# A change to a kernel

A Trainium2 kernel in raw Bass. Each change is traced through the code before it is run; then its result is given, and at the end why.

## The inputs

From the reference program:

~~~python
kernel_name = 'mk_flamingo_gated_d2_seqx_r2_84a324'
~~~

The reference program's inputs, by name, type and shape:

~~~text
x: float32 [8, 512, 512]
fside_BxSxS_0: float32 [8, 512, 512]
ctx_1024: float32 [8, 77, 512]
g_xattn: float32 [2]
g_ffn: float32 [2]
L0_xattn_Wq: float32 [512, 512]
L0_xattn_Wk: float32 [512, 512]
L0_xattn_Wv: float32 [512, 512]
L0_xattn_Wlq: float32 [512, 512]
L0_xattn_Wlk: float32 [512, 512]
L0_xattn_Wo: float32 [512, 512]
L0_xattn_bo: float32 [512]
L0_ffn_w1: float32 [2048, 512]
L0_ffn_conv_w: float32 [2048, 1, 3]
L0_ffn_conv_b: float32 [2048]
L0_ffn_w2: float32 [512, 2048]
L1_xattn_Wq: float32 [512, 512]
L1_xattn_bq: float32 [512]
L1_xattn_Wk: float32 [512, 512]
L1_xattn_bk: float32 [512]
L1_xattn_Wv: float32 [512, 512]
L1_xattn_bv: float32 [512]
L1_xattn_Wo: float32 [512, 512]
L1_xattn_bo: float32 [512]
L1_ffn_wf: float32 [512, 512]
L1_ffn_uf: float32 [512, 512]
L1_ffn_bf: float32 [512]
L1_ffn_wi: float32 [512, 512]
L1_ffn_ui: float32 [512, 512]
L1_ffn_bi: float32 [512]
L1_ffn_wc: float32 [512, 512]
L1_ffn_uc: float32 [512, 512]
L1_ffn_bc: float32 [512]
L1_ffn_wo: float32 [512, 512]
L1_ffn_uo: float32 [512, 512]
L1_ffn_bo: float32 [512]
L1_ffn_in_c: float32 [512]
~~~

## The kernel

This version passes the check below. Parts that the changes do not touch are left out, as marked.

~~~python
import concourse.bass as bass
from concourse import mybir
from contextlib import ExitStack
F32 = mybir.dt.float32
F32R = mybir.dt.float32r
BF16 = mybir.dt.bfloat16
FP16 = mybir.dt.float16
I8 = mybir.dt.int8
ALU = mybir.AluOpType
ACT = mybir.ActivationFunctionType
AX = mybir.AxisListType.X
P = 128
B = 8
S = 512
D = 512
T = S // P
C = D // P
H = 16
DH = D // H
HG = P // DH
G = 77
# ... lines 22 to 30 left out
    def __init__(self, sem, turn, per, base=0):
        self.sem, self.turn, self.per, self.base, self.done = sem, turn, per, base, 0
# ... lines 33 to 42 left out
    for sem in sems:
        eng.sem_inc(sem, 1)
class Pass:
    def __init__(self, nc, name):
        self.nc, self.name, self.stack, self.sems = nc, name, ExitStack(), []
# ... lines 48 to 55 left out
    def sb(self, name, shape, dt=F32):
        return self.stack.enter_context(self.nc.sbuf_tensor(f"{self.name}_{name}", shape, dt))
    def ps(self, name, shape):
        return self.stack.enter_context(self.nc.psum_tensor(f"{self.name}_{name}", shape, F32))
    def sem(self, name):
        self.sems.append(self.nc.alloc_semaphore(f"{self.name}_{name}"))
        return self.sems[-1]
# ... lines 63 to 73 left out
def make_identity(pool, ident, sem):
    pool.memset(ident, 0.0).then_inc(sem, 1)
    pool.wait_ge(sem, 1)
    pool.affine_select(out=ident, in_=ident, compare_op=ALU.not_equal, fill=1.0, base=0,
                       pattern=[[-1, P]], channel_multiplier=1).then_inc(sem, 1)
# ... lines 79 to 96 left out
    def wait(self, eng, n=None):
        eng.wait_ge(self.lo_done, len(self.names) if n is None else n)
def context_pass(nc, ctx, Wlq, Wlk, Wk, Wv, bk, bv, w1, w2, wep_s, k1_s, v1_s, t1_s, t2_s, undo_s, next_wq, next_wk, x, f, WA, WB, XROW, FROW, ident, stored):
    N = B * G
    NT = -(-N // P)
    RING = 6
# ... lines 103 to 111 left out
    with Pass(nc, "ctx") as ps:
        W = {"lq": WA, "lk": WB, "v": WA, "k": [ps.sb(f"k{h}", [P, C, D], F32R) for h in "hl"], "next_q": WA, "next_k": WB}
        ones = ps.sb("ones", [P, P])
# ... lines 115 to 117 left out
        X = ps.sb("x", [P, NT, D])
        XT = [ps.sb(f"xt{h}", [P, C, N], F32R) for h in "hl"]
        RQS = ps.sb("rq", [P, SLOTS, D])
        RQ = [RQS[:, i, :] for i in range(SLOTS)]
        E = [ps.sb(f"e{i}", [P, C, HG, DH]) for i in range(2)]
# ... lines 123 to 138 left out
        ln = LayerNorm(ps, XROW, XROW)
        shift = ps.sb("shift", [P, T])
        s_row, s_rown, s_frow, s_rows, s_norm = (ps.sem(n) for n in ("row", "rown", "frow", "rows", "norm"))
        s_x, s_const, s_ident, s_masks = (ps.sem(n) for n in ("x", "const", "ident", "masks"))
# ... lines 143 to 148 left out
        s_store = ps.sem("store")
# ... lines 150 to 447 left out
class LayerNorm:
    DVE_N = 3 * T + 1
    def __init__(self, ps, X, XN):
        self.X, self.XN = X, XN
# ... lines 452 to 457 left out
    def pool_setup(self, pool):
        pool.memset(self.power[:], -0.5).then_inc(self.s_power, 1)
        pool.memset(self.mv[:, :, 2:3], EPS).then_inc(self.s_power, 1)
        pool.wait_ge(self.s_power, 2)
# ... lines 462 to 481 left out
    def scale(self, dve, b, me):
        dve.wait_ge(self.s_rstd, b + 1)
# ... lines 484 to 490 stand in the diff
    HEAD = [("s", 0), ("m", 1, 2)]
# ... lines 492 to 523 left out
    LATE = [(kind, -1, B) for kind in ("av", "sum", "bs", "bo")]
# ... lines 525 to 563 left out
    with Pass(nc, "att") as ps:
        W = {"q": W_QO[0], "k": W_QO[1], "v": [ps.sb(f"wv{h}", [P, C, D], F32R) for h in "hl"]}
        ones = ps.sb("ones", [P, DH])
        share = ps.sb("share", [P, P], F32R)
        XT = [ps.sb(f"xt{h}", [P, C, S], F32R) for h in "hl"]
# ... lines 569 to 579 left out
        O = ps.sb("o", [P, T, P])
# ... lines 581 to 583 left out
        ln = LayerNorm(ps, X, X)
        shift = ps.sb("shift", [P, T])
        E = [ps.sb(f"num{k}", [P, HG, S]) for k in range(T)]
        ES = ps.sb("es", [P, HG, S])
        w = Weights(ps, [(Wv, W["v"][0][:], W["v"][1][:])], [E[T - 1][:]])
        ROWS_N = 2 * T + 2
        s_norm = ps.sem("norm")
# ... lines 591 to 597 stand in the diff
        high = {n: ps.sem(f"high_{n}") for n in ("x", "f", "e", "k")}
        s_sn, s_max, s_st, s_exp, s_pv, s_sum = (ps.sem(n) for n in ("sn", "max", "st", "exp", "pv", "sum"))
# ... lines 600 to 610 left out
        def heads(j):
            return slice(DH * j, DH * j + DH)
# ... lines 613 to 626 left out
        def _(sp):
            def rows(a, b):
                return a[bass.ds(b, 1), :, :].rearrange("o (t p) d -> p (o t) d", p=P)
            def load_x(b):
                sp.dma_start(X[:], rows(x, b)).then_inc(s_x, 16)
            def load_f(b):
                sp.dma_start(F[:], rows(f, b)).then_inc(s_f, 16)
# ... lines 634 to 636 left out
            def store(b, c):
                sp.wait_ge(taken["bo"], b * C + c + 1)
                sp.dma_start(o_s[bass.ds(b, 1), :, c * P:c * P + P].rearrange("o (t p) n -> p (o t) n", p=P),
                             O[:]).then_inc(s_store, 16)
# ... lines 641 to 656 left out
            sp.sem_inc(s_x, 16)
            sp.sem_inc(s_f, 16)
            for c in range(C):
                load_routers(0, c)
            sp.wait_ge(s_ones, 1)
            for row in (0, DH):
                sp.dma_start(OT[row:row + 1, :], lead.bo.rearrange("(o n) -> o n", o=1)).then_inc(s_bias, 16)
            sp.dma_start(lead.TG[:], lead.g.partition_broadcast(P)).then_inc(s_gate, 16)
            sp.dma_start(lead.TGX[:], lead.gx.partition_broadcast(P)).then_inc(s_gate, 16)
# ... lines 666 to 673 left out
            sp.dma_start(lead.undo[:], lead.undo_s).then_inc(s_undo, 16)
            turn(0, first=True)
            sp.dma_start(lead.CW[:].rearrange("p (i k) -> p i k", k=3),
                         lead.conv_w.rearrange("(i p) o k -> p i (o k)", p=P)).then_inc(s_conv, 16)
# ... lines 678 to 685 left out
            sp.wait_ge(made["f"], QUADS)
            sp.dma_start(F[:], kxn(lead.Wo)).then_inc(s_nextw, 16)
            sp.wait_ge(made["x"], QUADS)
            sp.dma_start(X[:], rows(x, 0)).then_inc(s_nextx, 16)
            sp.wait_ge(made["k"], QUADS)
            sp.wait_ge(s_store, C * 16)
            sp.dma_start(f32(W_QO[1][1][:]), rows(o_s, 0)).then_inc(s_nexto, 16)
            turn(B - 1)
# ... lines 694 to 703 stand in the diff
            pool.memset(ones[:], 1.0).then_inc(s_ones, 1)
# ... lines 705 to 714 stand in the diff
                    ln.pool_power(pool, turn + 2)
# ... lines 716 to 722 stand in the diff
            clock(pool, step, lambda: ln.pool_power(pool, 1), lambda: ln.pool_power(pool, B))
        @block.tensor
        def _(pe):
            def job(task, inner={}):
# ... lines 727 to 732 left out
                if kind in ("x", "f"):
                    if kind == "x":
                        pe.wait_ge(s_norm, (turn + rel // C) * T + T)
                    else:
                        pe.wait_ge(s_f, (turn + rel // C) * 16 + 16)
# ... lines 738 to 762 left out
                elif kind == "av":
                    pe.wait_ge(s_exp, n * T + T)
                    pe.wait_ge(taken["v"], (turn + rel // C) * C + C)
                    for k in range(T):
                        for j in range(HG):
                            if HG * k + j in inner:
                                for_maximum(turn, *inner[HG * k + j])
                            last = pe.matmul(out[heads(j), :], V[:, k, c * P + DH * j:c * P + DH * j + DH], E[k][:, j, :],
                                             start=(k == 0), stop=(k == T - 1))
# ... lines 772 to 780 stand in the diff
                    for t in range(T):
                        last = pe.transpose(out[:, t * P:t * P + P], src[:, t * P:t * P + P], ident[:])
                last.then_inc(made[kind], 1)
            def scores(turn, i, k):
# ... lines 785 to 787 left out
                wait_some(pe, s_exp, n * T + k)
# ... lines 789 to 798 left out
            def for_maximum(turn, rel, m):
# ... lines 800 to 803 left out
                if m == WIDE_MAX:
                    wait_some(pe, s_exp, n * T - T)
# ... lines 806 to 816 left out
            def first_rows(t):
                if t == 0:
                    pe.wait_ge(s_ones, 8)
                    pe.wait_ge(s_bolo, 1)
                    pe.wait_ge(s_nextlo, 2)
                    pe.wait_ge(s_max, QUADS * N_MAX)
# ... lines 823 to 856 left out
        def _(act):
            act.sem_inc(s_norm, T)
            def job(task):
                kind, rel, turn = task
                n, c = turn * C + rel, rel % C
                src = bank(task)
                if kind in ("v", "bs", "bo"):
                    return
                act.wait_ge(made[kind], n + 1)
                if kind == "x":
                    wait_some(act, made["q"], (turn + rel // C) * C)
                    act.activation(XT[0][:, c, :], src, ACT.Copy).then_inc(high["x"], 1)
                elif kind == "f":
                    wait_some(act, made["k"], (turn + rel // C) * C)
                    wait_some(act, made["v"], (turn + rel // C) * C)
                    act.activation(FT[0][:, c, :], src, ACT.Copy).then_inc(high["f"], 1)
                elif kind == "q":
                    wait_some(act, made["e"], n - 1)
                    act.activation(QF[c % 2][:], src, ACT.Copy).then_inc(taken["q"], 1)
                elif kind in ("e", "k"):
                    wait_some(act, s_st, (n - 3) * T)
                    own = {"e": QT, "k": KT}[kind][0][c]
                    act.activation(own[:], src, ACT.Copy).then_inc(high[kind], 1)
                elif kind == "nm":
                    wait_some(act, s_st, (n - 1) * T)
                    act.activation(NM[c % 2][0:TOP, :], src[0:TOP, :], ACT.Copy).then_inc(taken["nm"], 1)
                elif kind == "av":
                    wait_some(act, made["bo"], n)
                    if isinstance(n, int) and n == 0:
                        act.wait_ge(s_bolo, 1)
                    act.activation(OT[:], src, ACT.Copy).then_inc(taken["av"], 1)
                else:
                    wait_some(act, made["bs"], n)
                    act.activation(ST[:], src, ACT.Copy).then_inc(taken["sum"], 1)
# ... lines 891 to 943 left out
        def _(dve):
            dve.sem_inc(s_dve, ROWS_N)
            dve.sem_inc(ln.s_var, 1)
            def job(task):
                kind, rel, turn = task
                n, c = turn * C + rel, rel % C
                src = bank(task)
                if kind in ("x", "f"):
                    halves = {"x": XT, "f": FT}[kind]
                    dve.wait_ge(high[kind], n + 1)
                    dve.tensor_tensor(halves[1][:, c, :], src, f32(halves[0][:, c, :]),
                                      ALU.subtract).then_inc(taken[kind], 1)
                elif kind in ("e", "k"):
                    own = {"e": QT, "k": KT}[kind]
                    dve.wait_ge(high[kind], n + 1)
                    dve.tensor_tensor(own[1][c][:], src, f32(own[0][c][:]), ALU.subtract).then_inc(taken[kind], 1)
                elif kind == "v":
                    dve.wait_ge(made["v"], n + 1)
                    wait_some(dve, made["av"], turn * C)
                    dve.tensor_copy(V[:, c, :], src).then_inc(taken["v"], 1)
                elif kind == "bs":
                    dve.wait_ge(made["bs"], n + 1)
                    wait_some(dve, taken["bo"], n)
                    dve.reciprocal(RD[:], src.rearrange("p (t j r) -> p t j r", t=T, j=HG)[:, :, :, 0]
                                   ).then_inc(taken["bs"], 1)
                elif kind == "bo":
                    dve.wait_ge(made["bo"], n + 1)
                    dve.wait_ge(taken["bs"], n + 1)
                    wait_some(dve, s_store, n * 16)
                    dve.tensor_tensor(O[:].rearrange("p t (j r) -> p t j r", j=HG),
                                      src.rearrange("p (t j r) -> p t j r", t=T, j=HG),
                                      RD[:].unsqueeze(3).broadcast_to([P, T, HG, DH]), ALU.mult).then_inc(taken["bo"], 1)
# ... lines 976 to 1028 left out
            def ahead():
                dve.wait_ge(s_ones, 3)
# ... lines 1031 to 1040 left out
                low = slice(DH, DH + 1)
                dve.wait_ge(s_bohi, 1)
# ... lines 1043 to 1055 stand in the diff
            def following(i):
                if i == 1:
                    dve.wait_ge(s_nexthi, 1)
                    dve.tensor_tensor(W_QO[0][1][:], F[:], f32(W_QO[0][0][:]), ALU.subtract).then_inc(s_nextlo, 1)
# ... lines 1060 to 1064 left out
def quantising_columns(dve, me, A, R, Q, F, undone):
# ... lines 1066 to 1068 left out
    me.inc(dve.tensor_scalar(F[:], R[:], undone, None, ALU.mult))
    me.join(dve)
    me.inc(dve.tensor_scalar(Q[:], Q[:], 127.0, None, ALU.mult))
class Lead:
    ROWS_N = LayerNorm.DVE_N + 5 + T + 1
# ... lines 1074 to 1079 stand in the diff
        self.XQ = tile("rows_whole", [P, T, D], BF16)
        self.A1, self.R1, self.Q1, self.F1 = (tile(f"row_{n}", [P, T]) for n in ("max", "floor", "scale", "undo"))
    def row_maxima(self, dve, XN, me):
        me.join(dve)
        me.inc(dve.tensor_reduce(self.A1[:], XN[:], AX, ALU.max, apply_absolute_value=True))
    def quantised_rows(self, dve, XN, me, first_factors_read=None, rows_read=None):
# ... lines 1086 to 1095 left out
        me.inc(dve.tensor_scalar(self.XQ[:], XN[:], ROUND, 127.0, ALU.subtract, ALU.min))
def row_broadcast(pe, out, columns, ident):
    for t in range(T):
# ... lines 1099 to 1105 stand in the diff
        W1 = ps.sb("w1", [P, C, HID], BF16)
        W2 = ps.sb("w2", [P, HT, D], BF16)
# ... lines 1108 to 1118 stand in the diff
        FB = ps.sb("fb", [P, S])
        QB = ps.sb("qb", [P, S])
        HS = [ps.sb(f"hs{i}", [P, HG, S + 2]) for i in range(2)]
# ... lines 1122 to 1127 stand in the diff
        c_ps = ps.ps("c", [P, HG, 512])
        a_ps = ps.ps("a", [P, 512])
        b_ps = ps.ps("b", [P, 512])
# ... lines 1131 to 1137 stand in the diff
        s_h, s_hs, s_go, s_conv, s_silu, s_abs, s_max, s_am = (
            ps.sem(n) for n in ("h", "hs", "go", "conv", "silu", "abs", "max", "am"))
        s_amT, s_scaled, s_quant, s_y, s_out = (ps.sem(n) for n in ("amT", "scaled", "quant", "y", "out"))
        ROWS_N = lead.ROWS_N
        RAW = W1[:].bitcast(F32).rearrange("p k n -> p (k n)")
        raw = [RAW[:, D * C * i:D * C * i + D * C].rearrange("p (k n) -> p k n", k=C) for i in range(2)]
# ... lines 1144 to 1156 left out
        def _(sp):
            sp.sem_inc(s_o, 16)
            sp.sem_inc(s_x, 16)
            def load_first(group):
                own = slice(HG * P * group, HG * P * group + HG * P)
                sp.dma_start(W1[:, :, own], w1.rearrange("p (k n) -> p k n", k=C)[:, :, own]).then_inc(s_w1[group], 16)
            load_first(0)
            sp.wait_ge(s_x1, T)
            sp.dma_start(f32(OL[:]), batch_rows(o_s, 1)).then_inc(s_o, 16)
            for group in range(1, GROUPS):
                load_first(group)
            def store(b):
                for t in range(T):
                    sp.wait_ge(s_out, b * T + t + 1)
                    sp.dma_start(batch_rows(x2_s, b)[:, t, :], XR[:, t, :]).then_inc(s_store, 16)
            def turn(b, back, front, after):
                if front:
                    sp.wait_ge(s_xm, b + 1)
                    sp.dma_start(X[:], batch_rows(x, b + 1)).then_inc(s_x, 16)
                if not back:
                    sp.dma_start(W2[:].rearrange("p k n -> p (k n)"), w2).then_inc(s_w2, 16)
                if after:
                    sp.wait_ge(s_x1, (b + 2) * T)
                    sp.dma_start(f32(OL[:]), batch_rows(o_s, b + 2)).then_inc(s_o, 16)
                if back:
# ... lines 1182 to 1187 stand in the diff
            sp.wait_ge(s_xm, B)
            sp.wait_ge(s_store, T * 16)
            sp.dma_start(X[:], batch_rows(x2_s, 0)).then_inc(s_nextx, 16)
            turn(B - 1, True, False, False)
            sp.wait_ge(s_h, B * PAIRS)
# ... lines 1193 to 1215 stand in the diff
                    pe.wait_ge(s_olo, a + 1)
# ... lines 1217 to 1242 left out
            def first_factors(a):
                pe.wait_ge(s_xqt, a * C + 3)
                row_broadcast(pe, b_ps[:], F1, ident[:]).then_inc(s_row1, 1)
# ... lines 1246 to 1351 left out
                second(B - 1, t, False)
# ... lines 1353 to 1359 stand in the diff
            def laid_out(a):
# ... lines 1361 to 1396 left out
            def handed_on(b, back):
                if back:
                    if not known(b, 2):
                        act.wait_ge(s_store, (b - 1) * T * 16)
                    act.wait_ge(s_xm, b)
                    act.activation(XR[:], XM[:], ACT.Copy).then_inc(s_xr, 1)
                    act.wait_ge(s_xr, b)
                act.wait_ge(s_rows, (b + 1) * ROWS_N)
                act.activation(XM[:], X[:], ACT.Copy).then_inc(s_xm, 1)
# ... lines 1406 to 1436 left out
            act.wait_ge(s_store, (B - 1) * T * 16)
            act.wait_ge(s_xm, B)
            act.activation(XR[:], XM[:], ACT.Copy).then_inc(s_xr, 1)
# ... lines 1440 to 1442 left out
            for i, weights in enumerate((WO, O)):
# ... lines 1444 to 1446 left out
        def _(dve):
            dve.sem_inc(s_olo, 1)
# ... lines 1449 to 1455 stand in the diff
                              CW[:].unsqueeze(2).broadcast_to([P, HT * 3, DH]), ALU.mult).then_inc(s_dg, 1)
            dve.tensor_scalar(undo[:, 1:2], undo[:, 1:2], TG[:, 0:1], None, ALU.mult).then_inc(s_undo2, 1)
            dve.wait_ge(s_undo2, 1)
            def row_tile(a, t, me):
                if t == 0:
                    dve.wait_ge(s_x, a * 16 + 16)
# ... lines 1462 to 1580 left out
            for i, weights in enumerate((WO, O)):
                out_rows(B - 1, i, False)
                dve.wait_ge(s_nexthi, i + 1)
# ... lines 1584 to 1590 stand in the diff
            [("att", 1, 0), ("q", 1, 1), ("q", 2, 1)]]
# ... lines 1592 to 1596 left out
    LATE = [("att", 2, B - 1), ("att", 3, B - 1)] + [("out", t, B - 1) for t in range(T)]
# ... lines 1598 to 1611 left out
    def former(turn, job):
        at, shift = place(turn, job)
        if at < 2:
            return None
        kind, i, b = SEQUENCE[at - 2]
# ... lines 1617 to 1623 stand in the diff
        XR = ps.sb("xr", [P, T, D])
        XT = [ps.sb(f"xt{h}", [P, C, S], F32R) for h in "hl"]
# ... lines 1626 to 1631 left out
        E = [ps.sb(f"e{i}", [P, HG * T, G]) for i in range(2)]
# ... lines 1633 to 1637 left out
        pt_ps = [ps.ps(f"pt{i}", [P, 512]) for i in range(2)]
# ... lines 1639 to 1646 stand in the diff
        s_xhi, s_ahi, s_bo = (ps.sem(n) for n in ("xhi", "ahi", "bo_added"))
        s_s, s_neg, s_sub, s_exp, s_sum, s_rd, s_nrm = (
            ps.sem(n) for n in ("s", "neg", "sub", "exp", "sum", "rd", "nrm"))
        s_pt, s_pte = ps.sem("pt"), ps.sem("pte")
        STAGE = ps.sb("stage", [P, C, D])
# ... lines 1652 to 1677 left out
        def _(sp):
            start_at_one(sp, s_store)
            sp.dma_start(BO[:], bo.partition_broadcast(P)).then_inc(s_cols, 16)
            sp.dma_start(TG[:], g.partition_broadcast(P)).then_inc(s_cols, 16)
            sp.dma_start(BQ[:], bq.rearrange("(c p) -> p c", p=P), allow_slow_non_contiguous=True).then_inc(s_cols, 16)
            def rows(a, b):
                return a[bass.ds(b, 1), :, :].rearrange("o (t p) d -> p (o t) d", p=P)
            def load_x(b):
                sp.dma_start(X[:], rows(x2_s, b)).then_inc(s_x, 16)
# ... lines 1687 to 1690 left out
            def load_values(b):
                sp.dma_start(V[:].rearrange("r c j n -> r (c j n)"),
                             v1_s[bass.ds(b, 1), :, :].rearrange("o r n -> r (o n)")).then_inc(s_v, 16)
            def store(b):
                sp.wait_ge(taken["out"], b * T + T)
                sp.dma_start(rows(x3_s, b), XR[:]).then_inc(s_store, 16)
            def turn(b, first, last):
# ... lines 1698 to 1706 left out
                if not first:
                    store(b - 1)
                    sp.wait_ge(s_store, b * 16 + 1)
                    sp.dma_start(XR[:], rows(x2_s, b)).then_inc(s_xr, 16)
            sp.sem_inc(s_x, 16)
            load_x(1)
            load_keys(0, 0)
# ... lines 1714 to 1719 stand in the diff
            with sp.Fori(0, B - 3) as i:
                sp.wait_ge(s_dve, (i + 3) * ln.DVE_N)
# ... lines 1722 to 1724 left out
            sp.wait_ge(s_dve, B * ln.DVE_N)
            sp.wait_ge(s_store, 17)
            sp.dma_start(X[:], rows(x3_s, 0)).then_inc(s_nextx, 16)
            turn(B - 1, False, True)
# ... lines 1729 to 1742 stand in the diff
            def bias_added(b):
                pool.wait_ge(s_xr, b * 16 + 16)
                pool.tensor_tensor(XR[:], XR[:], BO[:].unsqueeze(1).broadcast_to([P, T, D]),
                                   ALU.add).then_inc(s_bo, 1)
            def group(b, c):
                last = isinstance(b, int) and b >= B - 2
# ... lines 1749 to 1756 left out
                if c == 3 and isinstance(b, int) and b == B - 1:
# ... lines 1758 to 1760 left out
                if c == 3 and isinstance(b, int) and b == B - 1:
                    ln.pool_power(pool, B)
# ... lines 1763 to 1769 stand in the diff
                earlier = former(turn, task)
                if earlier:
                    pe.wait_ge(taken[earlier[0]], earlier[2] * C + earlier[1] + 1)
                if kind == "x":
                    pe.wait_ge(s_dve, (b + 1) * ln.DVE_N)
                    for t in range(T):
                        last = pe.transpose(out[:, t * P:t * P + P], XN[:, t, i * P:i * P + P], ident[:])
                elif kind == "q":
                    pe.wait_ge(taken["x"], b * C + C)
                    last = split3(nc, out, lambda h, k: W["q"][h][:, k, i * P:i * P + P],
                                  lambda h, k: XT[h][:, k, :], range(C))
                elif kind == "out":
                    pe.wait_ge(taken["att"], b * C + C)
                    last = split3(nc, out, lambda h, k: AT[h][:, k, i * P:i * P + P],
                                  lambda h, k: W["o"][h][:, k, :], range(C))
                else:
                    pe.wait_ge(s_pte, b * H + HG * i + HG)
                    pe.wait_ge(s_v, b * 16 + 16)
                    for j in range(HG):
                        last = pe.matmul(out[DH * j:DH * j + DH, :], V[:, i, j, :], PT[i % 2][j][:],
                                         start=True, stop=True)
                last.then_inc(made[kind], 1)
# ... lines 1792 to 1833 left out
        def _(act):
            def gates():
                act.wait_ge(s_cols, 48)
                act.activation(TG[:], TG[:], ACT.Tanh).then_inc(s_act0, 1)
            def job(turn, task):
                kind, i, b = task
                if kind == "out":
                    return
                src = bank(turn, task)
                act.wait_ge(made[kind], b * C + i + 1)
                if kind == "x":
                    wait_some(act, made["q"], b * C)
                    act.activation(XT[0][:, i, :], src, ACT.Copy).then_inc(s_xhi, 1)
                elif kind == "q":
                    if isinstance(b, int) and b == 0:
                        act.wait_ge(s_cols, 48)
                    else:
                        act.wait_ge(s_s, quad(b - 1, i) + 1)
                    act.activation(QT[:, i, :], src, ACT.Identity, bias=BQ[:, i:i + 1]).then_inc(taken["q"], 1)
                else:
                    wait_some(act, made["out"], b * C)
                    act.activation(AT[0][:, i, :], src, ACT.Copy).then_inc(s_ahi, 1)
# ... lines 1856 to 1859 left out
            def next_load(n):
                if n:
                    act.wait_ge(s_nextlo, n)
                act.dma_start(STAGE[:], kxn(next_w[n])).then_inc(s_nextw, 16)
            def next_high(n):
                act.wait_ge(s_nextw, n * 16 + 16)
                act.activation(NEXT[n][0][:], STAGE[:], ACT.Copy).then_inc(s_nexthi, 1)
            def exponentials(b, c):
                act.wait_ge(s_sub, quad(b, c) + 1)
                wait_some(act, s_nrm, quad(b, c) - 1)
                act.activation(E[c % 2][:], SM[c % 2][:].rearrange("p j t g -> p (j t) g"), ACT.Exp,
                               scale=SCALE).then_inc(s_exp, 1)
            def group(b, c):
# ... lines 1873 to 1882 left out
                at = (b - B + 2) * C + c if isinstance(b, int) else -1
# ... lines 1884 to 1887 left out
            def ahead():
# ... lines 1889 to 1894 stand in the diff
                for task in LATE:
                    job(B, task)
            clock(act, group, ahead, late)
        @block.vector
        def _(dve):
            dve.sem_inc(s_dve, ln.DVE_N)
            dve.sem_inc(ln.s_var, 1)
            def job(turn, task):
                kind, i, b = task
                src = bank(turn, task)
                if kind == "out":
                    dve.wait_ge(s_bo, b + 1)
                    dve.wait_ge(made["out"], b * C + i + 1)
                    dve.scalar_tensor_tensor(XR[:, i, :], src, TG[:, 1:2], XR[:, i, :],
                                             ALU.mult, ALU.add).then_inc(taken["out"], 1)
                elif kind != "q":
                    halves, high = {"x": (XT, s_xhi), "att": (AT, s_ahi)}[kind]
                    dve.wait_ge(high, b * C + i + 1)
                    dve.tensor_tensor(halves[1][:, i, :], src, f32(halves[0][:, i, :]),
                                      ALU.subtract).then_inc(taken[kind], 1)
            def minus_max(b, c):
# ... lines 1916 to 1919 left out
                wait_some(dve, s_exp, i - 1)
                dve.tensor_tensor(SM[c % 2][:], s_v4, MX[c % 2][:].unsqueeze(3).broadcast_to([P, HG, T, G]),
                                  ALU.add).then_inc(s_sub, 1)
            def sums(b, c):
                i = quad(b, c)
                dve.wait_ge(s_exp, i + 1)
                wait_some(dve, s_nrm, i - 1)
                dve.tensor_reduce(SU[c % 2][:], E[c % 2][:], AX, ALU.add).then_inc(s_sum, 1)
                dve.wait_ge(s_sum, i + 1)
                dve.reciprocal(RD[c % 2][:], SU[c % 2][:]).then_inc(s_rd, 1)
            def normalise(b, part, first=False):
                me = Steps(s_dve, b, ln.DVE_N)
                if part == 0:
                    dve.wait_ge(s_x, b * 16 + 16)
# ... lines 1934 to 1938 left out
            def next_low(n):
                dve.wait_ge(s_nexthi, n + 1)
                dve.tensor_tensor(NEXT[n][1][:], STAGE[:], f32(NEXT[n][0][:]), ALU.subtract).then_inc(s_nextlo, 1)
# ... lines 1942 to 1965 left out
            def ahead():
                for task in AHEAD:
                    job(-1, task)
                for part in range(2):
                    normalise(1, part)
                dve.wait_ge(s_act0, 1)
            def late():
# ... lines 1973 to 1982 stand in the diff
        CC = ps.sb("cc", [P, C, 2], F32R)
        ones = ps.sb("ones", [2, 2])
        BO = ps.sb("bo", [P, D])
        XW = ps.sb("xw", [P, C, S])
        SW = ps.sb("sw", [P, C, D])
# ... lines 1988 to 1993 left out
        U0T = ps.sb("u0", [2, 3, S])
# ... lines 1995 to 2001 stand in the diff
        s_x, s_store, s_dve, s_pj, s_xw, s_hi, s_lo = (
            ps.sem(n) for n in ("x", "store", "dve", "pj", "xw", "hi", "lo"))
# ... lines 2004 to 2006 left out
        names = [(gates[n][1], WU[n], 0.5) for n in range(3)] + [(wo, WO, 1.0), (uo, WX[0], 0.5)]
# ... lines 2008 to 2022 left out
        def _(sp):
# ... lines 2024 to 2026 left out
            sp.sem_inc(s_x, 16)
            load(sp, 0)
            load(sp, 1)
            sp.dma_start(C0[:], in_c.rearrange("(c p) -> p c", p=P), allow_slow_non_contiguous=True).then_inc(s_cols, 16)
            for n in range(3):
                sp.dma_start(BG[n][:], gates[n][2].rearrange("(c p) -> p c", p=P),
                             allow_slow_non_contiguous=True).then_inc(s_cols, 16)
            sp.dma_start(BO[:], bo.partition_broadcast(P)).then_inc(s_cols, 16)
# ... lines 2035 to 2037 left out
            def store(b):
# ... lines 2039 to 2044 stand in the diff
                store(b)
            load(sp, NG + 1)
            sp.wait_ge(s_pj, B * C)
            load(sp, NG)
# ... lines 2049 to 2063 stand in the diff
                    pe.wait_ge(s_b0, 1)
                if c >= 2 or not isinstance(a, int) or a:
                    pe.wait_ge(s_xw, a * C + c - 1)
                for t in range(T):
                    last = pe.transpose(pj_ps[c % 2][:, t * P:t * P + P], XN[:, t, c * P:c * P + P], ident[:])
# ... lines 2069 to 2079 left out
            def first_state():
                pe.wait_ge(s_cc, 2)
                for n in range(3):
# ... lines 2083 to 2086 left out
                    for k in range(C):
                        for half in range(2):
# ... lines 2089 to 2094 stand in the diff
                        last = pe.matmul(pj_ps[1][:, n * C + m:n * C + m + 1], U0[n][:, m * P:m * P + P],
                                         ones[:, 0:1], start=True, stop=True)
# ... lines 2097 to 2126 left out
            for t in range(T):
                if t >= 2:
                    pe.wait_ge(s_ycd, t - 1)
                split3(nc, pj_ps[t % 2][:], lambda h, k: CH[h][:, k, t * P:t * P + P],
                       lambda h, k: WX[0][h][:, k, :], range(C)).then_inc(s_yc, 1)
# ... lines 2132 to 2135 left out
        def _(act):
            start_at_one(act, s_gt)
            def rows_high(a):
                if not isinstance(a, int) or a:
                    act.wait_ge(s_store, 1 + a * 16)
# ... lines 2141 to 2237 left out
def output_pass(nc, x3_s, xt_s, g, WO, YC, XT7, out):
    RING = 3
    ORDER = [B - 1] + list(range(B - 1))
    with Pass(nc, "out") as ps:
        TG = ps.sb("tg", [P, 2])
        X = [ps.sb(f"x{i}", [P, T, D]) for i in range(RING)]
        XW = [ps.sb(f"xw{i}", [P, C, S]) for i in range(RING)]
        XT = [[ps.sb(f"xt{h}{i}", [P, C, S], F32R) for h in "hl"] for i in range(2)]
# ... lines 2246 to 2250 left out
        s_store = [ps.sem(f"store{i}") for i in range(RING)]
# ... lines 2252 to 2286 left out
        def _(act):
# ... lines 2288 to 2296 left out
            def store(n):
# ... lines 2298 to 2322 left out
        def _(dve):
# ... lines 2324 to 2336 left out
            for n in range(B - 1):
# ... lines 2338 to 2340 left out
                dve.tensor_tensor(Z[n % 2][:], z_ps[n % 2][:], YC, ALU.add).then_inc(s_add, 1)
# ... lines 2342 to 2353 left out
def build(nc, I, out):
    def scratch(name, shape, dt=F32):
        return nc.dram_tensor(name, shape, dt).ap()
    routers = scratch("routers", (B, P, C, P))
    context_keys = scratch("context_keys", (P, C * B * G))
    context_values = scratch("context_values", (B, G, D))
    heads, x2, x3 = (scratch(n, (B, S, D)) for n in ("heads", "x2", "x3"))
# ... lines 2361 to 2363 left out
    with ExitStack() as kept:
        def tile(name, shape, dt=F32, stack=kept):
            return stack.enter_context(nc.sbuf_tensor(name, shape, dt))
# ... lines 2367 to 2373 stand in the diff
            rows_b = tile("rows_b", [P, T, D], F32, middle)
            context_pass(nc, I["ctx_1024"], I["L0_xattn_Wlq"], I["L0_xattn_Wlk"], I["L1_xattn_Wk"],
                         I["L1_xattn_Wv"], I["L1_xattn_bk"], I["L1_xattn_bv"], I["L0_ffn_w1"], I["L0_ffn_w2"],
                         routers, context_keys, context_values, ternary[0], ternary[1], undo, I["L0_xattn_Wq"],
                         I["L0_xattn_Wk"], I["x"], I["fside_BxSxS_0"], weights_a, weights_b, rows, rows_b, ident, stored)
# ... lines 2379 to 2395 stand in the diff
               "L1_ffn_wo", "L1_ffn_uo")
# ... lines 2397 to 2411 left out
~~~

## The check

Each version is built for the chip and then run in the instruction-level simulator with its race detector on. The run must end, and the outputs must be finite and agree with the reference within bounds. A version can fail by a data race, a semaphore race, a deadlock, NaN or inf, wrong values, a read of memory that it has not written, or a refusal by the build. The simulator fills memory that was never written with NaN and refuses most reads of bytes that still belong to an earlier tile.

## Change 1, to the kernel above

~~~diff
--- before.py
+++ after.py
@@ -484,7 +484,7 @@
         for t in range(T):
             me.inc(dve.tensor_scalar(self.XN[:, t, :], self.X[:, t, :], self.mv[:, t, 0:1],
                                      self.rstd[:, t:t + 1], ALU.subtract, ALU.mult))
-def attention_pass(nc, x, f, Wv, wep_s, o_s, W_QO, X, F, lead, ident, stored):
+def attention_pass(nc, x, f, Wv, wep_s, o_s, W_QO, X, F, lead, ident, stored, s_store):
     QUADS = B * C
     K_AT, Q_AT, AV_AT = 2, 5, 8
     WIDE_MAX = "wide"
@@ -591,7 +591,7 @@
         KINDS = ("x", "f", "q", "e", "k", "v", "nm", "av", "sum", "bs", "bo")
         ps.sems.append(stored)
         s_ones = ps.sem("ones")
-        s_x, s_f, s_store, s_dve = (ps.sem(n) for n in ("x", "f", "store", "dve"))
+        s_x, s_f, s_dve = (ps.sem(n) for n in ("x", "f", "dve"))
         s_wr = [ps.sem(f"wr{c}") for c in range(C)]
         made = {n: ps.sem(f"made_{n}") for n in KINDS}
         taken = {n: ps.sem(f"taken_{n}") for n in KINDS}
@@ -694,10 +694,8 @@
             store(B - 1, C - 1)
             sp.wait_ge(s_undo, 16)
             sp.wait_ge(s_conv, 16 + HT * 16)
-            sp.wait_ge(s_store, QUADS * 16)
         @block.gpsimd
         def _(pool):
-            ln.pool_setup(pool)
             pool.memset(OT[:], 0.0).then_inc(s_ones, 1)
             for i in range(2):
                 pool.memset(MX[i][:], 0.0).then_inc(s_ones, 1)
@@ -705,10 +703,13 @@
             pool.memset(f32(share[:]), 1.0).then_inc(s_ones, 1)
             pool.sem_inc(ln.s_rstd, 1)
             pool.memset(f32(lead.pick[:]), 0.0).then_inc(s_ones, 1)
-            pool.wait_ge(s_ones, 6)
+            pool.tensor_copy(lead.identb[:], ident[:]).then_inc(s_ones, 1)
+            pool.wait_ge(s_ones, 7)
             for i, row in enumerate((0, DH)):
                 pool.memset(f32(lead.pick[row:row + 1, :]), 1.0).then_inc(s_ones, 1)
-                pool.wait_ge(s_ones, 7 + i)
+                pool.wait_ge(s_ones, 8 + i)
+            pool.wait_ge(stored, 32)
+            ln.pool_setup(pool)
             def step(turn, i):
                 n = turn * C + i
                 if i == 3 and here(turn) < B - 2:
@@ -716,7 +717,7 @@
                 pool.wait_ge(s_exp, n * T + 2)
                 wait_some(pool, made["sum"], n)
                 pool.tensor_tensor(ES[:], E[0][:], E[1][:], ALU.add).then_inc(s_sum, 1)
-                for k in (2, 3):
+                for k in ((2,) if n == QUADS - 1 else (2, 3)) if isinstance(n, int) else (2, 3):
                     pool.wait_ge(s_exp, n * T + k + 1)
                     pool.wait_ge(s_sum, n * 3 + k - 1)
                     pool.tensor_tensor(ES[:], ES[:], E[k][:], ALU.add).then_inc(s_sum, 1)
@@ -772,9 +773,14 @@
                         if k < T - 1:
                             last.then_inc(s_pv, 1)
                 elif kind == "sum":
-                    pe.wait_ge(s_sum, n * 3 + 3)
+                    final = isinstance(n, int) and n == QUADS - 1
+                    pe.wait_ge(s_sum, n * 3 + (2 if final else 3))
+                    if final:
+                        pe.wait_ge(s_exp, n * T + T)
                     for j in range(HG):
-                        last = pe.matmul(out[heads(j), :], ones[:], ES[:, j, :], start=True, stop=True)
+                        last = pe.matmul(out[heads(j), :], ones[:], ES[:, j, :], start=True, stop=not final)
+                        if final:
+                            last = pe.matmul(out[heads(j), :], ones[:], E[T - 1][:, j, :], start=False, stop=True)
                 else:
                     src, whole = {"bs": (ST, "sum"), "bo": (OT, "av")}[kind]
                     pe.wait_ge(taken[whole], n + 1)
@@ -1043,13 +1049,13 @@
                 dve.tensor_tensor(lead.BO[low, :], OT[low, :], f32(lead.BO[low, :]), ALU.subtract).then_inc(s_bolo, 1)
             def late():
                 ln.aggregate(dve, rows0)
-                for task in LATE:
-                    job(task)
                 dve.wait_ge(ln.s_rstd, B + 1)
                 for t in range(T):
                     rows0.inc(dve.tensor_scalar(F[:, t, :], X[:, t, :], ln.mv[:, t, 0:1], ln.rstd[:, t:t + 1],
                                                 ALU.subtract, ALU.mult))
                 lead.row_maxima(dve, F, rows0)
+                for task in LATE:
+                    job(task)
                 dve.wait_ge(s_undo, 16)
                 lead.quantised_rows(dve, F, rows0)
                 rows0.end()
@@ -1074,6 +1080,7 @@
     def __init__(self, tile, Wo, bo, gx, g, undo_s, conv_w, conv_b):
         self.Wo, self.bo, self.gx, self.g, self.undo_s, self.conv_w, self.conv_b = Wo, bo, gx, g, undo_s, conv_w, conv_b
         self.pick = tile("pick", [P, P], F32R)
+        self.identb = tile("identity_bf16", [P, P], BF16)
         self.BO = tile("out_bias", [P, D], F32R)
         self.TG, self.TGX, self.undo = (tile(n, [P, 2]) for n in ("gate", "gate_x", "undo_both"))
         self.CW, self.CB = tile("conv_taps", [P, HT * 3]), tile("conv_bias", [P, HT])
@@ -1099,7 +1106,7 @@
         last = pe.matmul(out[:, t * P:t * P + P], columns[:, t:t + 1].broadcast_to([P, P]), ident,
                          start=True, stop=True)
     return last
-def quantised_ffn_pass(nc, x, o_s, w1, w2, x2_s, next_wq, next_wo, WO, O, X, XN, lead):
+def quantised_ffn_pass(nc, x, o_s, w1, w2, x2_s, next_wq, next_wo, WO, O, X, XN, lead, ident, heads_stored, s_store):
     GROUPS = HT // HG
     PAIRS = HT // 2
     with Pass(nc, "ffn") as ps:
@@ -1108,11 +1115,9 @@
         CW, CB, pick, BO, TG, TGX, undo = lead.CW, lead.CB, lead.pick, lead.BO, lead.TG, lead.TGX, lead.undo
         XQ, F1 = lead.XQ, lead.F1
         DG = ps.sb("dg", [P, HT * 3, DH])
-        ident = ps.sb("ident", [P, P])
-        identb = ps.sb("identb", [P, P], BF16)
+        identb = lead.identb
         diagonal = ps.sb("diagonal", [P, DH])
         XM = ps.sb("xm", [P, T, D])
-        XR = ps.sb("xr", [P, T, D])
         OH, OL = O
         XQT = ps.sb("xqt", [P, C, S], BF16)
         A2, R2, Q2, F2 = (ps.sb(n, [P, T]) for n in ("a2", "r2", "q2", "f2"))
@@ -1122,6 +1127,7 @@
         SS = ps.sb("ss", [P, HT, S])
         S8 = [ps.sb(f"s8{i}", [P, HG, S], I8) for i in range(2)]
         SQ = ps.sb("sq", [P, HT, S], BF16)
+        XR = ps.sb("xr", [P, T, D])
         AB = ps.sb("ab", [P, HG, S])
         AM = ps.sb("am", [P, HG, S])
         h_ps = ps.ps("h", [P, 2, 512])
@@ -1131,7 +1137,8 @@
         ln = LayerNorm(ps, X, XN)
         s_ident, s_undo2, s_w2, s_dg = (ps.sem(n) for n in ("ident", "undo2", "w2load", "dg"))
         s_w1 = [ps.sem(f"w1load{i}") for i in range(GROUPS)]
-        s_x, s_o, s_store = ps.sem("x"), ps.sem("o"), ps.sem("store")
+        s_x, s_o = ps.sem("x"), ps.sem("o")
+        ps.sems.append(heads_stored)
         s_ohi, s_olo, s_x1, s_xadd, s_rows, s_cols = (ps.sem(n) for n in ("ohi", "olo", "x1", "xadd", "rows", "cols"))
         s_xm, s_xr, s_xt, s_xqt, s_row1, s_row2, s_fb, s_qb = (
             ps.sem(n) for n in ("xm", "xr", "xt", "xqt", "row1", "row2", "fb", "qb"))
@@ -1182,6 +1189,7 @@
                     store(b - 1)
             turn(0, False, True, True)
             turn(1, True, True, True)
+            sp.wait_ge(heads_stored, B * C * 16)
             with sp.Fori(0, LAST - FIRST) as i:
                 turn(i + FIRST, True, True, True)
             turn(LAST, True, True, False)
@@ -1193,23 +1201,18 @@
             for i, next_w in enumerate((next_wq, next_wo)):
                 sp.dma_start(raw[i], kxn(next_w)).then_inc(s_nextw[i], 16)
             store(B - 1)
-            sp.wait_ge(s_store, B * T * 16)
         @block.gpsimd
         def _(pool):
-            make_identity(pool, ident[:], s_ident)
-            pool.wait_ge(s_ident, 2)
-            pool.tensor_copy(identb[:], ident[:]).then_inc(s_ident, 1)
             for i in range(2):
                 pool.memset(HS[i][:, :, 0:1], 0.0).then_inc(s_ident, 1)
                 pool.memset(HS[i][:, :, S + 1:S + 2], 0.0).then_inc(s_ident, 1)
-            pool.wait_ge(s_ident, 7)
+            pool.wait_ge(s_ident, 4)
             ln.pool_setup(pool)
             pool.sem_inc(ln.s_rstd, 1)
             with pool.Fori(0, B) as b:
                 ln.pool_power(pool, b + 1)
         @block.tensor
         def _(pe):
-            pe.wait_ge(s_ident, 7)
             pe.sem_inc(s_x1, T)
             def attention_out(a, t):
                 if t == 0:
@@ -1353,7 +1356,6 @@
         @block.scalar
         def _(act):
             act.sem_inc(s_ohi, 1)
-            act.wait_ge(s_ident, 7)
             def high(a):
                 act.wait_ge(s_o, a * 16 + 16)
                 act.activation(OH[:], f32(OL[:]), ACT.Copy).then_inc(s_ohi, 1)
@@ -1449,7 +1451,7 @@
             dve.sem_inc(s_xadd, T)
             dve.sem_inc(s_rows, ROWS_N)
             dve.sem_inc(ln.s_var, 1)
-            dve.wait_ge(s_ident, 7)
+            dve.wait_ge(s_ident, 4)
             dve.tensor_reduce(diagonal[:], ident[:].rearrange("p (j q) -> p q j", j=HG), AX, ALU.add).then_inc(s_dg, 1)
             dve.wait_ge(s_dg, 1)
             dve.tensor_tensor(DG[:], diagonal[:].unsqueeze(1).broadcast_to([P, HT * 3, DH]),
@@ -1584,7 +1586,7 @@
                 dve.tensor_tensor(weights[1][:], raw[i], f32(weights[0][:]), ALU.subtract).then_inc(s_nextlo, 1)
             for t in range(2, T):
                 out_rows(B - 1, t, False)
-def context_attention_pass(nc, x2_s, g, bq, bo, k1_s, v1_s, x3_s, next_w, WQ, WO, X, XN, NEXT):
+def context_attention_pass(nc, x2_s, g, bq, bo, k1_s, v1_s, x3_s, next_w, WQ, WO, X, XN, NEXT, ident, rows_stored, s_store):
     TURN = [[("att", 2, -1), ("q", 3, 0), ("x", 0, 1), ("x", 1, 1), ("x", 2, 1), ("x", 3, 1)],
             [("att", 3, -1), ("q", 0, 1), ("out", 0, -1), ("out", 1, -1)],
             [("out", 2, -1), ("out", 3, -1), ("att", 0, 0)],
@@ -1617,7 +1619,6 @@
         return kind, i, shift + b
     with Pass(nc, "xat") as ps:
         W = {"q": WQ, "o": WO}
-        ident = ps.sb("ident", [P, P])
         BQ = ps.sb("bq", [P, C])
         BO = ps.sb("bo", [P, D])
         TG = ps.sb("tg", [P, 2])
@@ -1639,8 +1640,9 @@
         pj_ps = [ps.ps(f"pj{i}", [P, 512]) for i in range(2)]
         s_v4 = s_ps[:, :, 0:T * G].rearrange("p j (t g) -> p j t g", t=T)
         ln = LayerNorm(ps, X, XN)
-        s_ident, s_cols, s_act0, s_pool = (ps.sem(n) for n in ("ident", "cols", "act0", "pool"))
-        s_x, s_xr, s_v, s_store, s_dve = (ps.sem(n) for n in ("x", "xr", "v", "store", "dve"))
+        s_cols, s_act0, s_pool = (ps.sem(n) for n in ("cols", "act0", "pool"))
+        s_x, s_xr, s_v, s_dve = (ps.sem(n) for n in ("x", "xr", "v", "dve"))
+        ps.sems.append(rows_stored)
         s_k = [ps.sem(f"k{half}") for half in range(2)]
         made = {n: ps.sem(f"made_{n}") for n in ("x", "q", "att", "out")}
         taken = {n: ps.sem(f"taken_{n}") for n in ("x", "q", "att", "out")}
@@ -1714,6 +1716,7 @@
             load_keys(0, 1)
             load_values(0)
             sp.dma_start(XR[:], rows(x2_s, 0)).then_inc(s_xr, 16)
+            sp.wait_ge(rows_stored, B * T * 16)
             sp.wait_ge(s_dve, 2 * ln.DVE_N)
             load_x(2)
             turn(0, True, False)
@@ -1729,14 +1732,13 @@
             for t in range(T):
                 sp.wait_ge(taken["out"], (B - 1) * T + t + 1)
                 sp.dma_start(rows(x3_s, B - 1)[:, t, :], XR[:, t, :]).then_inc(s_store, 16)
-            sp.wait_ge(s_store, (B - 1 + T) * 16 + 1)
         @block.gpsimd
         def _(pool):
-            make_identity(pool, ident[:], s_ident)
             ln.pool_setup(pool)
             pool.sem_inc(ln.s_rstd, 1)
             def ahead():
                 ln.pool_power(pool, 1)
+                pool.wait_ge(rows_stored, B * T * 16)
                 pool.wait_ge(s_act0, 1)
                 pool.tensor_scalar(BO[:], BO[:], TG[:, 1:2], None, ALU.mult).then_inc(s_pool, 1)
                 pool.wait_ge(s_pool, 1)
@@ -1763,7 +1765,6 @@
             clock(pool, group, ahead, lambda: None)
         @block.tensor
         def _(pe):
-            pe.wait_ge(s_ident, 2)
             def job(turn, task):
                 kind, i, b = task
                 out = bank(turn, task)
@@ -1889,6 +1890,7 @@
                 for task in AHEAD:
                     job(-1, task)
                 gates()
+                act.wait_ge(rows_stored, B * T * 16)
             def late():
                 for j in range(HG):
                     taken_out(B - 1, C - 1, j)
@@ -1973,10 +1975,9 @@
                 for task in LATE:
                     job(B, task)
             clock(dve, group, ahead, late)
-def recurrence_pass(nc, x3_s, gates, wo, uo, bo, in_c, xt_s, WO, YC, XT, WX, X, XN):
+def recurrence_pass(nc, x3_s, gates, wo, uo, bo, in_c, xt_s, WO, YC, XT, WX, X, XN, ident, rows_stored):
     with Pass(nc, "rec") as ps:
         WU = [[ps.sb(f"wu{n}{h}", [P, C, D], F32R) for h in "hl"] for n in range(3)]
-        ident = ps.sb("ident", [P, P])
         BG = [ps.sb(f"bg{n}", [P, C]) for n in range(3)]
         B0 = ps.sb("b0", [P, 3, C])
         C0 = ps.sb("c0", [P, C])
@@ -1995,7 +1996,8 @@
         U0 = [U0T[:, n, :] for n in range(3)]
         g_ps = [[ps.ps(f"g{n}{i}", [P, 512]) for n in range(3)] for i in range(2)]
         pj_ps = [ps.ps(f"pj{i}", [P, 512]) for i in range(2)]
-        s_ident, s_cols, s_act0, s_dve0 = (ps.sem(n) for n in ("ident", "cols", "act0", "dve0"))
+        s_ones, s_cols, s_act0, s_dve0 = (ps.sem(n) for n in ("ones", "cols", "act0", "dve0"))
+        ps.sems.append(rows_stored)
         ln = LayerNorm(ps, X, XN)
         s_wl = [ps.sem(f"wl{i}") for i in range(4)]
         s_whi, s_wlo = ps.sem("whi"), ps.sem("wlo")
@@ -2039,6 +2041,7 @@
                 sp.wait_ge(s_xw, b * C + C)
                 sp.dma_start(xt_s[bass.ds(b, 1), :, :].rearrange("o p n -> (o p) n"),
                              XW[:].rearrange("p c n -> p (c n)")).then_inc(s_store, 16)
+            sp.wait_ge(rows_stored, (B - 1 + T) * 16 + 1)
             with sp.Fori(0, B - 1) as b:
                 sp.wait_ge(s_dve, (b + 1) * ln.DVE_N)
                 sp.dma_start(X[:], rows(x3_s, b + 1)).then_inc(s_x, 16)
@@ -2049,15 +2052,13 @@
             sp.wait_ge(s_store, 1 + B * 16 - 16)
         @block.gpsimd
         def _(pool):
-            make_identity(pool, ident[:], s_ident)
-            pool.memset(ones[:], 1.0).then_inc(s_ident, 1)
+            pool.memset(ones[:], 1.0).then_inc(s_ones, 1)
             ln.pool_setup(pool)
             pool.sem_inc(ln.s_rstd, 1)
             with pool.Fori(0, B - 1) as b:
                 ln.pool_power(pool, b + 1)
         @block.tensor
         def _(pe):
-            pe.wait_ge(s_ident, 3)
             def transposed_rows(a, c):
                 pe.wait_ge(s_dve, (a + 1) * ln.DVE_N)
                 if c == 0 and isinstance(a, int) and a == 1:
@@ -2089,6 +2090,7 @@
                             last = pe.matmul(pj_ps[n % 2][0:2, :], CC[:, k, :], WU[n][half][:, k, :],
                                              start=(k == 0 and half == 0), stop=(k == C - 1 and half == 1))
                     last.then_inc(s_u0, 1)
+                pe.wait_ge(s_ones, 1)
                 pe.wait_ge(s_u0row, 3)
                 for n in range(3):
                     for m in range(C):
@@ -2367,7 +2369,8 @@
         def halves(name, stack=kept):
             return [tile(f"{name}_{h}", [P, C, D], F32R, stack) for h in "hl"]
         ident = tile("ident", [P, P])
-        stored = nc.alloc_semaphore("stored")
+        stored, heads_stored, x2_stored, x3_stored = (
+            nc.alloc_semaphore(n) for n in ("stored", "heads_stored", "x2_stored", "x3_stored"))
         rows = tile("rows", [P, T, D])
         weights_a, weights_b = halves("weights_a"), halves("weights_b")
         with ExitStack() as middle:
@@ -2379,17 +2382,17 @@
             with ExitStack() as both:
                 lead = Lead(lambda name, shape, dt=F32: tile(name, shape, dt, both), I["L0_xattn_Wo"], I["L0_xattn_bo"],
                             I["g_xattn"], I["g_ffn"], undo, I["L0_ffn_conv_w"], I["L0_ffn_conv_b"])
-                attention_pass(nc, I["x"], I["fside_BxSxS_0"], I["L0_xattn_Wv"], routers, heads, [weights_a, weights_b], rows, rows_b, lead, ident, stored)
+                attention_pass(nc, I["x"], I["fside_BxSxS_0"], I["L0_xattn_Wv"], routers, heads, [weights_a, weights_b], rows, rows_b, lead, ident, stored, heads_stored)
                 quantised_ffn_pass(nc, I["x"], heads, ternary[0], ternary[1], x2, I["L1_xattn_Wq"], I["L1_xattn_Wo"],
-                                   weights_a, weights_b, rows, rows_b, lead)
+                                   weights_a, weights_b, rows, rows_b, lead, ident, heads_stored, x2_stored)
             row_weights = [halves(f"row_weights{n}", middle) for n in range(3)]
             context_attention_pass(nc, x2, I["g_xattn"], I["L1_xattn_bq"], I["L1_xattn_bo"],
                                    context_keys.rearrange("p (c b g) -> b p c g", c=C, b=B),
                                    context_values, x3, [I["L1_ffn_w" + n] for n in "fic"], weights_a, weights_b,
-                                   rows, rows_b, row_weights)
+                                   rows, rows_b, row_weights, ident, x2_stored, x3_stored)
             recurrence_pass(nc, x3, [(I["L1_ffn_w" + n], I["L1_ffn_u" + n], I["L1_ffn_b" + n]) for n in "fic"],
                             I["L1_ffn_wo"], I["L1_ffn_uo"], I["L1_ffn_bo"], I["L1_ffn_in_c"], columns, weights_b,
-                            rows[:], weights_a, row_weights, rows, rows_b)
+                            rows[:], weights_a, row_weights, rows, rows_b, ident, x3_stored)
         output_pass(nc, x3, columns, I["g_ffn"], weights_b, rows[:], weights_a, out)
 _TRANSPOSED = ("L0_ffn_w1", "L0_ffn_w2", "L1_xattn_Wq", "L1_xattn_Wk", "L1_xattn_Wv", "L1_xattn_Wo",
                "L1_ffn_wf", "L1_ffn_uf", "L1_ffn_wi", "L1_ffn_ui", "L1_ffn_wc", "L1_ffn_uc",
~~~

### Trace

1. The hunks, in order.
 - Attention: `s_store` becomes a parameter (heads_stored). The closing `sp.wait_ge(s_store, QUADS * 16)` goes. Pool copies ident into `lead.identb`, its `s_ones` thresholds shift, and `ln.pool_setup` moves behind `stored` 32.
 - Attention: the last quad's ES sum drops k=3, and PE adds E[T-1] in PSUM. DVE `LATE` jobs move after `row_maxima`.
 - Lead gains identb (256 B).
 - FFN: ident and identb are no longer local, XR moves behind SQ, x2 stores count on x2_stored, and `heads_stored` is waited after turn(1). The `s_ident` target is 4.
 - Context attention: local ident goes; x3 stores use x3_stored; SP, Pool and ACT wait `rows_stored`.
 - Recurrence: local ident goes, `s_ones` is new, and SP waits `rows_stored` before its loop.
 - build: three semaphores and new arguments.

2. `s_ones`. Increments are OT 1, MX 3, ones 4, share 5, pick 6, identb 7, row 0 gives 8, row DH gives 9. Pool waits 7, 8, 9, which matches. PE's `first_rows` still has `pe.wait_ge(s_ones, 8)`, formerly the full count. Can PE read `pick` before row DH is 1.0? Pool waits 9 before any `step`, and only steps increment `s_sum`. The "sum" jobs of PE wait `s_sum` at n * 3 + 3, and `first_rows` also waits `s_max` at QUADS * N_MAX, at the end of the work. Those earlier sum waits order the memset, so the stale 8 is harmless. DVE's 3 covers OT and MX, and SP's 1 covers OT.

3. identb. Pool copies fp32 ident to bf16, both in SBUF, which is legal. ident was built in the context pass. The first reader is in the FFN pass, after the pass boundary and after Pool's wait for 7. This closes.

4. Last sum: B=8, C=4, QUADS=32. At n=30 the pool gives s_sum 91, 92, 93. At n=31 it gives 94 and 95. PE waits 31*3+2 = 95, then `s_exp` 128. LATE is (-1, B), so n = 31 as an int on PE. Pool's last step must also be peeled; `clock` is left out, but existing tests such as `b == B - 1` use the same int peeling. At n=0 and n=15 the three increments and target 3n+3 are unchanged. ES then holds E0+E1+E2.

5. The PSUM group: each j writes partitions 32j to 32j+31, start=True then start=False. The Trainium skill's PSUM page states that the zero region is bank × written quadrant, so j+1 does not clear j. The sum is right. E[3] has no later writer in the printed lines.

6. DVE late order: it now waits `s_rstd` B+1 before the last "bs" and "bo". Pool's power(B) follows its last step, which waits `made["sum"]` 31, the sum of quad 30, and s_exp 127. Neither needs bs or bo of quad 31, since those belong to LATE. No cycle is visible. `row_maxima` reads F after F is written, through the `me.join` of Steps.

7. heads_stored. "bo" of n waits `s_store` n * 16 before it writes O, so at n=31 stores 0 to 30 are complete, and only store 31 can be in flight at pass end. It writes o_s[7]. The FFN reads o_s[1], [2], [3] before `sp.wait_ge(heads_stored, B * C * 16)` = 512, and later batches after it. The DRAM side closes. One store at a time is in flight, so 512 is unambiguous.

8. The SBUF side: does an FFN tile over O get written while store 31 reads it? O lies behind Wv 16384, ones, share, XT and more tiles, deep in the pass. The early unguarded writes in the FFN are Pool's HS edges and DVE's diagonal and DG. Taking HT=16 from RAW, DG starts about 40 KB past the lead's start and HS about 63 KB. Full tiles such as SS, at about 79 to 112 KB, are written only after W1 and OL loads issued behind the store, matmuls and convolution. O's exact address rests on left-out tiles. No wait on `heads_stored` proves this order, and O's address is open, so it is a residual risk.

9. x2_stored: the XR copy for B-1 waits (B-1)*T*16 = 448, so four stores remain, reading FFN XR at about 132 to 141 KB. The next pass begins after 48 KiB of row_weights: BQ, BO, TG at about 49 to 51 KB, XR to about 59 KB, XT to about 76 KB. SP's early loads of BO, TG and XR and the XT writes of `ahead` stay below XR; at its former place they would have met it. ACT and Pool wait 8*4*16 = 512 before their groups, so those groups' writes to E and later tiles are guarded. load_x(1) and XR read batches 1 and 0, already stored; load_x(2) follows the wait.

10. x3_stored: it starts at 1 and gains 7*16 + 4*16, giving 177. The recurrence waits (7+4)*16+1 = 177. It does so before the loop reads x3_s, and X holds batch 0 already.

11. The xat XR lies at about 51 to 59 KB, and recurrence WU[0] at 49 to 65 KB. Is WU written while the last x3 stores read XR? The two `load(sp, ...)` calls precede the 177 wait, and no printed ACT or DVE wait names rows_stored. The halves should be formed by compute after a weight load issued behind the stores, though `load` itself is left out. The DMA page says issue order is not completion order, but also that within one queue of one SDMA engine an earlier descriptor has finished reading when a later one completes, so the guard is queue position and the wait on the load's semaphore rather than a wait on rows_stored. The stores are 256 KiB each and a weight load is 1 MiB on the same engines plus a conversion, so actual overlap is unlikely. This is the largest risk.

12. Removed waits. ident now comes from an earlier pass, so PE's and ACT's `s_ident` waits are needless for it. FFN HS edges: four memsets, DVE waits 4 before DG, and DG gates the convolution. Recurrence `ones` is covered by `pe.wait_ge(s_ones, 1)` before its use. Pool_setup's s_power count is local.

13. Space: the FFN and later passes lose ident; attention gains 256 B, and its total cannot be formed. Semaphores move from per-pass to shared, and each is appended to the pass that waits for it, so clearing follows its last wait.

14. Weighing: counts, values and DRAM reads close. Two store sources, O and the xat XR, are reused without a named wait, behind later same-queue loads. The riskiest new access is WU[0] over XR; what covers it is its dependence on a load issued after those stores. The forecast is a pass, with a data race as the main alternative.

Verdict before the run: it passes the check (chance of passing: 62 in 100).

### Result

The version passed the check.

## Why change 1 passed

A near version failed with a data race:

~~~text
RaceCondition: Single-core race (core 0)
READ(rec_ones) without proper synchronization with prior op WRITE(rec_ones) which is Pool instruction #198, but this READ is only synchronized with Pool instructions through #197.
Prior Instruction I-12296 :  PL Memset out=[dt.float32@rec_ones_set:[[2, 2], [1, 2]]] mode=Const constant=1065353216  update:S[rec_ones]++1
Current Instruction I-12444 :  PE Matmult wait:S[rec_u0row]>=3 out=[dt.float32@rec_pj1_set:[[512, 128], [1, 1]]] in=[dt.float32@rec_ones_set:[[2, 2], [1, 1]], dt.float32@rec_u0_set:[[1536, 2], [1, 128]]] start_tensor_calc=True stop_tensor_calc=True tile_size=(32, 128) tile_position=(0, 0) 
~~~

From that version to this one:

~~~diff
--- before.py
+++ after.py
@@ -2091,4 +2091,5 @@
                                              start=(k == 0 and half == 0), stop=(k == C - 1 and half == 1))
                     last.then_inc(s_u0, 1)
+                pe.wait_ge(s_ones, 1)
                 pe.wait_ge(s_u0row, 3)
                 for n in range(3):
~~~

The recurrence's `ones` tile was the easiest thing to lose. Before the change, `pool.memset(ones[:], 1.0)` incremented `s_ident`, and PE opened with `pe.wait_ge(s_ident, 3)`, which covered both ident and `ones`. The change drops that wait because ident now comes from an earlier pass. `ones` is still written locally by Pool, now under `s_ones`. What orders it is `pe.wait_ge(s_ones, 1)`, placed before the matmuls that take `ones[:, 0:1]`. The memset is the only printed increment of the recurrence's own `s_ones`, so a value of 1 means that it completed.

The near version differs by exactly that line. Its message names the pair: I-12296, the Pool memset of `rec_ones` that updates `rec_ones` by 1, and I-12444, the PE matmul whose only wait is `S[rec_u0row]>=3`. That read was synchronized with Pool only through #197, while the memset is #198. `s_u0row` says that the U0 operand is ready and orders nothing from this memset.

The rule comes from the message and the code: within a pass, a read by another engine needs a chain of waits from the write. The skill's overview agrees that engines synchronise only through semaphores. That the matmul would read stale bytes on a chip is not run.

The trace in hindsight. The forecast was right. Step 12 decided it: "covered by `pe.wait_ge(s_ones, 1)` before its use", though in one clause, while step 11 ranked another access as riskiest. Step 8 is false where it says "The early unguarded writes in the FFN are Pool's HS edges and DVE's diagonal and DG": `ln.pool_setup(pool)` also memsets `power` and `mv` there. Step 9 leaves out SP's `load_keys` and `load_values`, which precede its 512 wait. The counts 95, 448, 512 and 177 recount correctly. Steps 8, 9 and 11 rest on left-out tile lists or on `load`; step 13's clearing rests on unprinted lines. The pass settles the O and XR reuse doubts for the simulator only; on a chip they are not run.

To carry over. When a start-of-pass wait is removed because one tile moved to an earlier pass, list every other write that its count covered and find a wait, new or already there, that covers it before each one's first read.
